# Reordered opening loads and conversions, and a last-tile finish spread over four PSUM banks

A Trainium2 kernel in raw Bass, reviewed for correctness before it was run.

## The reference

~~~python
import numpy as np
import jax
import jax.numpy as jnp
def _softmax(x, axis=-1):
    return jax.nn.softmax(x, axis=axis)
def _gelu(x):
    return jax.nn.gelu(x, approximate=True)
def _silu(x):
    return jax.nn.silu(x)
def _sigmoid(x):
    return jax.nn.sigmoid(x)
def _layernorm(x, axis=-1, eps=1e-05):
    m = jnp.mean(x, axis=axis, keepdims=True)
    v = jnp.var(x, axis=axis, keepdims=True)
    return (x - m) / jnp.sqrt(v + eps)
def _scatter_add(tgt, idx, src, axis=0):
    return tgt.at[idx].add(src)
def _segment_sum(src, seg, n):
    return jax.ops.segment_sum(src, seg, n)
kernel_name = 'mk_cond_resid_d4_seqx_r4_aca9e0'
def setup_inputs(seed: int=0):
    np.random.seed(seed)
    _w = jnp.asarray
    def _rec_inputs():
        import jax
        import jax.numpy as jnp
        _rk = jax.random.key(seed)
        x = -7.109e-05 + 0.9999 * jax.random.normal(jax.random.fold_in(_rk, 1), (64, 64, 512), jnp.float32)
        _lenS = 64 - jax.random.randint(jax.random.fold_in(_rk, 7), (64,), 0, max(1, 64 // 4) + 1, jnp.int32)
        _lenS2 = 64 - jax.random.randint(jax.random.fold_in(_rk, 8), (64,), 0, max(1, 64 // 4) + 1, jnp.int32)
        itok_B_1_198 = jax.random.randint(jax.random.fold_in(_rk, 11), (64,), 1, 199, jnp.int32)
        itok_B_0_7 = jax.random.randint(jax.random.fold_in(_rk, 12), (64,), 0, 8, jnp.int32)
        fside_8xS_0 = -0.00162727 + 0.0609077 * jax.random.normal(jax.random.fold_in(_rk, 13), (8, 64), jnp.float32)
        return (x, itok_B_1_198, itok_B_0_7, fside_8xS_0)
    x, itok_B_1_198, itok_B_0_7, fside_8xS_0 = _rec_inputs()
    def _L0_cond_setup():
        import jax, jax.numpy as jnp
        import numpy as np
        B, C, T = (128, 64, 512)
        S, D = (200, 64)
        key = jax.random.key(seed)
        k1, k2, k3 = jax.random.split(key, 3)
        x = jax.random.normal(k1, (B, C, T), dtype=jnp.float32)
        conditions = jax.random.randint(k2, (B,), 0, S, dtype=jnp.int64)
        weights = jax.random.normal(k3, (S, C, D), dtype=jnp.float32) / jnp.sqrt(jnp.float32(C))
        return {'x': x, 'conditions': conditions, 'weights': weights}
    _L0_cond_all = _L0_cond_setup()
    _L0_cond_in = {k: v for k, v in _L0_cond_all.items() if k in ('weights',)}
    del _L0_cond_all
    def _L1_cond_setup():
        import jax, jax.numpy as jnp
        import numpy as np
        B, C, D, T, N_SUBJECTS = (128, 64, 64, 512, 8)
        key = jax.random.key(seed)
        kx, ks, kw = jax.random.split(key, 3)
        x = jax.random.normal(kx, (B, C, T), dtype=jnp.float32)
        subjects = jax.random.randint(ks, (B,), 0, N_SUBJECTS, dtype=jnp.int64)
        weights = jax.random.normal(kw, (N_SUBJECTS, C, D), dtype=jnp.float32) * (1.0 / C ** 0.5)
        return {'x': x, 'subjects': subjects, 'weights': weights}
    _L1_cond_all = _L1_cond_setup()
    _L1_cond_in = {k: v for k, v in _L1_cond_all.items() if k in ('weights',)}
    del _L1_cond_all
    def _L2_cond_setup():
        import jax, jax.numpy as jnp
        import numpy as np
        B, C, T = (64, 64, 512)
        D, N = (64, 8)
        key = jax.random.key(seed)
        k_x, k_s, k_w, k_b = jax.random.split(key, 4)
        scale = 1.0 / np.sqrt(C)
        x = jax.random.normal(k_x, (B, C, T), dtype=jnp.float32)
        subjects = jax.random.randint(k_s, (B,), 0, N, dtype=jnp.int64)
        weights = jax.random.normal(k_w, (N, C, D), dtype=jnp.float32) * scale
        bias = jax.random.normal(k_b, (N, D), dtype=jnp.float32) * scale
        return {'x': x, 'subjects': subjects, 'weights': weights, 'bias': bias}
    _L2_cond_all = _L2_cond_setup()
    _L2_cond_in = {k: v for k, v in _L2_cond_all.items() if k in ('weights',)}
    del _L2_cond_all
    def _L3_cond_setup():
        import jax, jax.numpy as jnp
        import numpy as np
        def _lora_linear(x, W, A, B, adapter_indices):
            base = jnp.einsum('bsd,df->bsf', x, W)
            Ai = A[adapter_indices]
            Bi = B[adapter_indices]
            lora = jnp.einsum('bsr,brf->bsf', jnp.einsum('bsd,bdr->bsr', x, Ai), Bi)
            return base + lora
        key = jax.random.key(seed)
        ks = jax.random.split(key, 10)
        H, I, N, R = (512, 2048, 8, 16)
        B, S = (4, 512)
        std_h = 1.0 / np.sqrt(H)
        std_i = 1.0 / np.sqrt(I)
        x = jax.random.normal(ks[0], (B, S, H), dtype=jnp.float32)
        adapter_indices = jax.random.randint(ks[1], (B,), 0, N, dtype=jnp.int32)
        Wg = jax.random.normal(ks[2], (H, I), dtype=jnp.float32) * std_h
        Wu = jax.random.normal(ks[3], (H, I), dtype=jnp.float32) * std_h
        Wd = jax.random.normal(ks[4], (I, H), dtype=jnp.float32) * std_i
        Ag = jax.random.normal(ks[5], (N, H, R), dtype=jnp.float32) * std_h
        Bg = jnp.zeros((N, R, I), dtype=jnp.float32) + 0.01
        Au = jax.random.normal(ks[6], (N, H, R), dtype=jnp.float32) * std_h
        Bu = jnp.zeros((N, R, I), dtype=jnp.float32) + 0.01
        Ad = jax.random.normal(ks[7], (N, I, R), dtype=jnp.float32) * std_i
        Bd = jnp.zeros((N, R, H), dtype=jnp.float32) + 0.01
        return {'x': x, 'Wg': Wg, 'Wu': Wu, 'Wd': Wd, 'Ag': Ag, 'Bg': Bg, 'Au': Au, 'Bu': Bu, 'Ad': Ad, 'Bd': Bd, 'adapter_indices': adapter_indices}
    _L3_cond_all = _L3_cond_setup()
    _L3_cond_in = {k: v for k, v in _L3_cond_all.items() if k in ('Wg', 'Wu', 'Wd', 'Ag', 'Bg', 'Au', 'Bu', 'Ad', 'Bd')}
    del _L3_cond_all
    return {'x': x, 'itok_B_1_198': itok_B_1_198, 'itok_B_0_7': itok_B_0_7, 'fside_8xS_0': fside_8xS_0, 'L0_cond_weights': _L0_cond_in['weights'], 'L1_cond_weights': _L1_cond_in['weights'], 'L2_cond_weights': _L2_cond_in['weights'], 'L3_cond_Wg': _L3_cond_in['Wg'], 'L3_cond_Wu': _L3_cond_in['Wu'], 'L3_cond_Wd': _L3_cond_in['Wd'], 'L3_cond_Ag': _L3_cond_in['Ag'], 'L3_cond_Bg': _L3_cond_in['Bg'], 'L3_cond_Au': _L3_cond_in['Au'], 'L3_cond_Bu': _L3_cond_in['Bu'], 'L3_cond_Ad': _L3_cond_in['Ad'], 'L3_cond_Bd': _L3_cond_in['Bd']}
def reference(x, itok_B_1_198, itok_B_0_7, fside_8xS_0, L0_cond_weights, L1_cond_weights, L2_cond_weights, L3_cond_Wg, L3_cond_Wu, L3_cond_Wd, L3_cond_Ag, L3_cond_Bg, L3_cond_Au, L3_cond_Bu, L3_cond_Ad, L3_cond_Bd):
    import jax
    import jax.numpy as jnp
    def _L0_cond_ref(x, conditions, weights):
        import jax, jax.numpy as jnp
        import numpy as np
        B, C, T = (128, 64, 512)
        S, D = (200, 64)
        w = weights[conditions]
        return jnp.einsum('bct,bcd->bdt', x, w)
    def _L1_cond_ref(x, subjects, weights):
        import jax, jax.numpy as jnp
        import numpy as np
        B, C, D, T, N_SUBJECTS = (128, 64, 64, 512, 8)
        w = weights[subjects]
        out = jnp.einsum('bct,bcd->bdt', x, w)
        return out
    def _L2_cond_ref(x, subjects, weights, bias):
        import jax, jax.numpy as jnp
        import numpy as np
        B, C, T = (64, 64, 512)
        D, N = (64, 8)
        w = weights[subjects]
        b = bias[subjects]
        out = jnp.einsum('bct,bcd->bdt', x, w)
        out = out + b[:, :, None]
        return out
    def _L3_cond_ref(x, Wg, Wu, Wd, Ag, Bg, Au, Bu, Ad, Bd, adapter_indices):
        import jax, jax.numpy as jnp
        import numpy as np
        def _lora_linear(x, W, A, B, adapter_indices):
            base = jnp.einsum('bsd,df->bsf', x, W)
            Ai = A[adapter_indices]
            Bi = B[adapter_indices]
            lora = jnp.einsum('bsr,brf->bsf', jnp.einsum('bsd,bdr->bsr', x, Ai), Bi)
            return base + lora
        gate = _lora_linear(x, Wg, Ag, Bg, adapter_indices)
        up = _lora_linear(x, Wu, Au, Bu, adapter_indices)
        h = jax.nn.silu(gate) * up
        return _lora_linear(h, Wd, Ad, Bd, adapter_indices)
    x = x + _L0_cond_ref(x, itok_B_1_198, L0_cond_weights)
    x = x + _L1_cond_ref(x, itok_B_0_7, L1_cond_weights)
    x = x + _L2_cond_ref(x, itok_B_0_7, L2_cond_weights, fside_8xS_0)
    x = x + _L3_cond_ref(x, L3_cond_Wg, L3_cond_Wu, L3_cond_Wd, L3_cond_Ag, L3_cond_Bg, L3_cond_Au, L3_cond_Bu, L3_cond_Ad, L3_cond_Bd, itok_B_0_7)
    return x
_drawn_inputs = setup_inputs
def setup_inputs(seed=0):
    import zlib
    import numpy as np
    out = dict(_drawn_inputs(seed))
    spreads = {'L3_cond_Bg': (0.009999999776482582, 0.6),
     'L3_cond_Bu': (0.009999999776482582, 0.6),
     'L3_cond_Bd': (0.009999999776482582, 0.6)}
    factors = {}
    for name, (base, spread) in spreads.items():
        noise = np.random.default_rng([zlib.crc32(name.encode()), seed]).standard_normal(out[name].shape)
        drawn = base * np.exp(spread * noise) if base else spread * noise
        out[name] = jnp.asarray(drawn.astype(out[name].dtype))
    for name, factor in factors.items():
        out[name] = (out[name] * factor).astype(out[name].dtype)
    return out
~~~

## The kernel before

This version passed the check below.

Parts that the change does not touch are left out, as marked.

~~~python
from contextlib import ExitStack
import concourse.bass as bass
from concourse import mybir
F32 = mybir.dt.float32
F32R = mybir.dt.float32r
I32 = mybir.dt.int32
U32 = mybir.dt.uint32
ALU = mybir.AluOpType
ACT = mybir.ActivationFunctionType
P = 128
SAMPLES, C, T = 64, 64, 512
ADAPTERS, RANK = 8, 16
HIDDEN = 2048
KC = T // P
BLOCKS = HIDDEN // P
PAIRS = SAMPLES // 2
HALVES = 2
HPAIRS = PAIRS // HALVES
TP = 4
TILES = HPAIRS // TP
TOK = TP * P
STEPS = BLOCKS * TILES
BODY = 2 * TILES
TURNS = STEPS // BODY
CHUNKS = ((0, 512), (512, 1024), (1024, 1536), (1536, 1664))
WCOLS = CHUNKS[-1][1]
GATE, UP, DOWN, ADOWN = (lo for lo, _ in CHUNKS)
NCH = len(CHUNKS)
ACH = 2
ADAPTERS_IN = -1
FIRST_BLOCK = ((), (), (0, 1), (2, 3))
CONV = ACH + NCH * BLOCKS
DB = TP + 1
BCH = 4
BCOLS = BLOCKS * 2 * P // BCH
def cond_resid_kernel(nc, x, subject, adapter, w0_rows, w1_rows, w2_rows, bias_t, w_all, a_all, b_rows, bd_rows, out):
    b_table = nc.dram_tensor("b_table", (2 * P * BLOCKS, 2 * P), F32).ap()
    e_table = nc.dram_tensor("e_table", (ADAPTERS * C, C), F32).ap()
    x3_next = nc.dram_tensor("x3_next", (HPAIRS, P, T), F32).ap()
    with ExitStack() as ctx:
        def sb(name, shape, dt=F32):
            return ctx.enter_context(nc.sbuf_tensor(name, shape, dt))
        def bank(name):
            return ctx.enter_context(nc.psum_tensor(name, [P, 512], F32))
        def sem(name):
            return ctx.enter_context(nc.semaphore(name))
# ... lines 47 to 174 left out
        bdown_mm = sem("bdown_mm")
        y_add = sem("y_add")
        idx_next = sem("idx_next")
        may_gather = sem("may_gather")
        block = ctx.enter_context(nc.Block())
        def conv(half, blk, c):
            if isinstance(blk, int) and blk == ADAPTERS_IN:
                return CONV * half + NCH + c + 1
            if isinstance(blk, int) and blk == 0:
                return CONV * half + c + 1
            return blk * NCH + (CONV * half + ACH + c + 1)
        def raw_loads(half, blk, c):
            if c >= ACH:
                return blk + (BLOCKS * half + 1)
            if isinstance(blk, int) and blk <= 0:
                return (BLOCKS + 1) * half + (2 if blk == ADAPTERS_IN else 1)
            return blk + ((BLOCKS + 1) * half + 2)
        def silus(n): return n + 1
        def hs(n): return n + 1
        def downs(n): return n + 1
        def adds(n): return n + 1
        def comb(q):
            return q + (TILES + 1 - HPAIRS)
        def layer_in(j, first_half):
            if first_half:
                tail = slice((TILES - 1) * TOK, TILES * TOK)
                return xt_hi[:, j, tail], xt_lo[:, j, tail]
            return xn_hi[:, :], xn_lo[:, :]
        def lows(q):
            if isinstance(q, int) and q < HPAIRS:
                return q // 2 + 1
            return q + (HPAIRS // 2 - HPAIRS + 1)
        ua_parts = [(xn_hi[:, :], xn_lo[:, :]), (ya_hi[:, :], ya_lo[:, :])]
        def tile_banks(t):
            if t == 0:
                return pg + pu, pg, pu
            return [px, pv, pd[0], pd[1]], [px, pv], [px, pv]
        finish_banks = [pd[0], pd[1], pv, pd[0]]
        def combination_bank(e):
            return pd[0] if isinstance(e, int) and 2 < e <= TILES else px
        OPENING = (("comb_in", 0), ("comb_out", 0), ("b", 0), ("x", 0), ("b", 1), ("w", 0), ("b", 2),
                   ("comb_in", 1), ("w", ADAPTERS_IN), ("comb_out", 1), ("b", 3), ("layer", 0),
                   ("transpose", 0), ("x", 1), ("comb_in", 2), ("products", 0), ("comb_out", 2), ("select", 0))
        EARLY = TILES - 1
        @block.sync
        def _(sp):
            def load_raw(half, blk, c):
                lo, hi = CHUNKS[c]
                if not isinstance(blk, int):
                    src = w_all[bass.ds(blk, 1), :, lo:hi].rearrange("a p n -> (a p) n")
                elif blk == ADAPTERS_IN:
                    src = a_all[:, lo:hi]
                else:
                    src = w_all[blk, :, lo:hi]
                sp.dma_start(w_raw[:, lo:hi], src).then_inc(raw_in[c], 16)
            def load_x(t):
                src = x[2 * TP * t:2 * TP * (t + 1)].rearrange("(q s) c t -> (s c) q t", s=2)
                sp.dma_start(acc[:, TP * t:TP * (t + 1), :], src).then_inc(x_in[t], 16)
            def load_b(j):
                sp.dma_start(b_raws[j], b_rows[:, j * BCOLS:(j + 1) * BCOLS]).then_inc(b_in[j], 16)
            def store_b(j):
                sp.wait_ge(b_lo_done, j + 1)
                table = b_table.rearrange("(g p k) n -> g p (k n)", g=2, k=BLOCKS)
                for part in range(2):
                    sp.dma_start(table[part, :, j * BCOLS:(j + 1) * BCOLS],
                                 b_parts[j][part].bitcast(F32)).then_inc(b_out[j], 16)
            def load_xn(q, slot):
                src = (x[2 * q:2 * q + 2] if isinstance(q, int) else x[bass.ds(q * 2, 2)])
                sp.dma_start(xn[:, slot, :], src.rearrange("s c t -> (s c) t")).then_inc(xn_in[slot], 16)
            sp.dma_start(ea_four[0], w1_rows.rearrange("(j p) n -> p j n", p=P)).then_inc(e0_in, 16)
            sp.dma_start(eb_four[0], w2_rows.rearrange("(j p) n -> p j n", p=P)).then_inc(e0_in, 16)
            sp.dma_start(ints[:, 0, :], subject.partition_broadcast(P)).then_inc(ints_in, 16)
            sp.dma_start(ints[:, 1, :], adapter.partition_broadcast(P)).then_inc(ints_in, 16)
            for s in range(2):
                sp.dma_start(bias_src[s * C:(s + 1) * C, :], bias_t).then_inc(ints_in, 16)
            load_b(0)
            load_x(0)
            load_b(1)
            sp.wait_ge(e_add, 1)
            sp.dma_start(e_table.rearrange("(j p) n -> p j n", p=P), e_sum[:, :, :]).then_inc(e_out, 16)
            load_b(2)
            sp.wait_ge(e_tile_in[0], 2 * TP * 16)
            load_b(3)
            for c in range(NCH):
                load_raw(0, 0, c)
            for c in range(ACH):
                sp.wait_ge(w_done, conv(0, 0, c))
                load_raw(0, ADAPTERS_IN, c)
            sp.dma_start(silu[:, :], bd_rows).then_inc(bdn_in, 16)
            load_x(1)
            for j in range(BCH):
                store_b(j)
            load_x(2)
            for c in range(ACH, NCH):
                sp.wait_ge(w_done, conv(0, 0, c))
                load_raw(0, 1, c)
            sp.wait_ge(e_sum_done, TILES)
            load_x(3)
            sp.wait_ge(bd_done, TILES)
            load_xn(HPAIRS, 0)
            load_xn(HPAIRS + 1, 1)
            def store_y(half, t):
                first = 2 * TP * (half * TILES + t)
                sp.wait_ge(y_add, half * HPAIRS + TP * (t + 1))
                sp.dma_start(out[first:first + 2 * TP].rearrange("(q s) c t -> (s c) q t", s=2),
                             acc[:, TP * t:TP * (t + 1), :]).then_inc(y_out[t], 16)
            def store_last_pairs(half):
                for q in range(HPAIRS - TP, HPAIRS):
                    first = 2 * (half * HPAIRS + q)
                    sp.wait_ge(y_add, half * HPAIRS + q + 1)
                    sp.dma_start(out[first:first + 2].rearrange("s c t -> (s c) t"), acc[:, q, :]
                                 ).then_inc(y_out[TILES - 1], 16)
            def load_x3(t):
                sp.wait_ge(y_out[t], 16)
                sp.dma_start(acc[:, TP * t:TP * (t + 1), :],
                             x3_next[TP * t:TP * (t + 1)].rearrange("q p t -> p q t")).then_inc(x3_in[t], 16)
            def after_conversion(half, i, k, last):
                blk = i * 2 + k // TILES
                if isinstance(i, int) and i == 0 and k < TILES:
# ... lines 294 to 296 left out
                for c in chunks:
                    if not last:
                        sp.wait_ge(w_done, conv(half, blk + 1, c))
                        load_raw(half, blk + 2, c)
                    elif half + 1 < HALVES:
# ... lines 302 to 304 left out
                        else:
                            sp.wait_ge(w_done, conv(half + 1, 0, c))
                            load_raw(half + 1, ADAPTERS_IN if c < ACH else 1, c)
            def body(half, i, last):
                for k in range(BODY):
                    blk = i * 2 + (k // TILES)
# ... lines 311 to 333 left out
            for half in range(HALVES):
                for c in range(ACH):
                    sp.wait_ge(w_done, conv(half, ADAPTERS_IN, c))
                    load_raw(half, 1, c)
                body(half, 0, False)
# ... lines 339 to 356 left out
        def _(gp):
# ... lines 358 to 384 left out
            def gather_b(half, m, parity, slot):
                for j in range(TP):
# ... lines 387 to 390 left out
                    ).then_inc(b_got_in[slot], 16)
            def comb_in(e):
                gp.wait_ge(e_hi_done, e + 1)
                gp.tensor_tensor(et_lo[:, 0:1, :], em_one[:, :, :], et_hi[:, 0:1, :], ALU.subtract)
# ... lines 395 to 397 left out
                gp.tensor_tensor(e_sum[:, 0:1, :], ea_one[:, :, 0:C], eb_one[:, :, :], ALU.add
                                 ).then_inc(e_sum_done, 1)
            def comb_out(e):
                gp.wait_ge(bd_hi_done, e)
                gp.tensor_tensor(bd_lo[:, 0:1, :], em_one[:, :, :], bd_hi[:, 0:1, :], ALU.subtract
# ... lines 403 to 418 left out
            def half_start(half):
# ... lines 420 to 423 left out
                if half:
                    gp.wait_ge(up_mm, half * STEPS)
                else:
                    for j in range(BCH):
# ... lines 428 to 436 left out
            def early_steps(half):
                for t in range(EARLY):
                    if half == 0 and t + 2 < TILES:
                        split_odd(t + 2)
                    step_lo(t % 2, half * STEPS + t)
                    gp.wait_ge(up_mm, half * STEPS + t + 1)
                    m = t + 2
                    if m == TILES:
# ... lines 445 to 453 left out
            def pair_work(i, k):
# ... lines 455 to 468 left out
                elif c == 2:
                    split_x(q, 0, xn[:, slot, :], False)
                    comb_out(e)
            def body(half, i, last, start=0):
                for k in range(start, BODY):
                    n = i * BODY + (half * STEPS + k)
# ... lines 475 to 497 left out
        def _(act):
            def copy(dst, src):
                return act.activation(dst, src, ACT.Copy)
            def comb_in(e, n):
                act.wait_ge(e_t_done, e + 1)
                if not (isinstance(e, int) and e == 0):
                    act.wait_ge(e_mm, e)
                copy(et_hi[:, 0:n, :], (em_four if n == TP else em_one)[:, 0:n, :])
                copy(eb_hi[:, 0:n, :], eb_four[e] if n == TP else eb_one[:, :, :]).then_inc(e_hi_done, 1)
            def comb_out(e, n, layers):
                act.wait_ge(e_masked, e)
                if not (isinstance(layers, int) and layers == 0):
# ... lines 510 to 562 left out
            def step_hi(n, slot, first=False):
                act.wait_ge(h_done, hs(n + 1))
                if not first:
                    act.wait_ge(down_mm, downs((n - 1) * DB))
                copy(h_hi[:, slot, :], h[:, :]).then_inc(h_hi_done, 1)
            def v_high(half, t):
                cols = slice(t * TOK, (t + 1) * TOK)
                act.wait_ge(v_masked, half * TILES + t + 1)
                act.wait_ge(up_mm, (half + 1) * STEPS - TILES + t + 1)
                copy(u[:, 0, cols], vacc[:, cols]).then_inc(v_hi_done, 1)
            def pair_work(i, k):
# ... lines 574 to 585 left out
            def first_block(half, k):
                for c in FIRST_BLOCK[k]:
                    act.wait_ge(a_mm, 2 * TILES * (half + 1))
                    if half and c >= ACH:
                        act.wait_ge(down_mm, downs(half * STEPS * DB))
                    w_high(half, 1, c, 1)
            def early_steps(half):
                for t in range(EARLY):
# ... lines 594 to 604 left out
                    if half == 0 and t < 2:
                        pair_work(0, t)
            def body(half, i, last, start=0):
                first = isinstance(i, int) and i == 0
                for k in range(start, BODY):
# ... lines 610 to 620 left out
                    elif not (last and (slot == 1 and half + 1 == HALVES)):
                        act.wait_ge(down_mm, downs((n - c) * DB))
                        if last and slot == 1:
                            w_high(half + 1, 0, c, 0)
# ... lines 625 to 633 left out
            for half in range(HALVES):
                if half:
                    for c in range(ACH):
                        act.wait_ge(up_mm, half * STEPS)
                        w_high(half, ADAPTERS_IN, c, 1)
                    transpose(half, 0)
# ... lines 640 to 648 left out
        def _(dve):
# ... lines 650 to 654 left out
            def masked(dst, src, n):
                return dve.tensor_tensor(
                    dst[:, 0:n, :].rearrange("p j (s d) -> p j s d", s=2),
                    src.unsqueeze(2).to_broadcast([P, n, 2, C]),
                    half_mask[:, :].unsqueeze(1).unsqueeze(3).to_broadcast([P, n, 2, C]), ALU.mult)
            def comb_in(e):
                if e == 0:
                    dve.wait_ge(e0_in, 2 * 16)
                else:
                    dve.wait_ge(e_tile_in[e - 1], 2 * TP * 16)
                if e >= 2:
                    dve.wait_ge(bd_done, e - 1)
# ... lines 667 to 681 left out
            def comb_in_one(e):
                dve.wait_ge(e_in, (e - TILES) * 2 * 16)
                dve.wait_ge(bd_done, e - 1)
                masked(em_one, ea_one[:, :, C:2 * C], 1).then_inc(e_t_done, 1)
            def comb_out(e, n):
                dve.wait_ge(e_mm, e + 1)
                dve.wait_ge(e_sum_done, e + 1)
                dve.tensor_tensor(e_sum[:, 0:n, :], combination_bank(e)[:, 0:n * C].rearrange("p (j d) -> p j d", j=n),
                                  e_sum[:, 0:n, :], ALU.add).then_inc(e_add, 1)
                if not (isinstance(e, int) and e == 0):
                    dve.wait_ge(e_add, e + 1)
# ... lines 693 to 702 left out
            def add_layer(q, dst, psum, bias_col):
                dve.wait_ge(layer_mm, q + 1)
                dve.scalar_tensor_tensor(out=dst, in0=psum[:, :], scalar=bias_col, in1=dst,
                                         op0=ALU.add, op1=ALU.add).then_inc(layer_add, 1)
            def transpose(half, t):
                g = half * TILES + t
# ... lines 709 to 730 left out
            def select(half, t):
# ... lines 732 to 735 left out
                if half:
                    dve.wait_ge(bdown_mm, (half - 1) * HPAIRS + TP * (t + 1))
                dve.wait_ge(sel_mm, (g + 1) * TP)
                for m, psum in enumerate(tile_banks(t)[2]):
# ... lines 740 to 744 left out
            def opening(events):
                for what, m in events:
# ... lines 747 to 754 left out
                    elif what == "x":
                        for j in (0, 2):
                            q = m * TP + j
                            hi, lo = layer_in(j, True)
                            dve.wait_ge(lx_hi, q + 1)
                            dve.tensor_tensor(lo, acc[:, q, :], hi, ALU.subtract).then_inc(lx_lo_v, 1)
                    elif what == "layer":
                        for j in range(TP):
# ... lines 763 to 795 left out
            def block_numbers():
# ... lines 797 to 802 left out
                link(dve.tensor_scalar(p_f[:, 2:3], p_int[:, 3:4], float(P), None, ALU.mult))
                link(dve.tensor_tensor(p_f[:, 3:4], p_f[:, 2:3], p_int[:, 4:5], ALU.add))
                link(dve.tensor_scalar(p_f[:, 2:3], p_f[:, 3:4], float(BLOCKS), None, ALU.mult))
                dve.tensor_scalar(idx_b0[:, :], pair_ad[:, :], float(RANK * BLOCKS), p_f[:, 2:3],
                                  ALU.mult, ALU.add).then_inc(idx_done, 1)
            def tables():
                link(dve.memset(pattern[:, :, :], 0.0))
# ... lines 810 to 814 left out
                for a in range(ADAPTERS):
                    link(dve.tensor_scalar((bias_n if a else bias)[:, :], pair_ad[:, :], float(a),
                                           bias_src[:, a:a + 1], ALU.is_equal, ALU.mult))
                    if a:
                        link(dve.tensor_tensor(bias[:, :], bias[:, :], bias_n[:, :], ALU.add))
            def step_h(n, slot, first=False):
                dve.wait_ge(up_mm, n + 1)
                dve.wait_ge(silu_done, silus(n + 1))
                if not first:
                    dve.wait_ge(h_lo_done, n)
                dve.tensor_tensor(h[:, :], silu[:, :], pu[slot][:, :], ALU.mult).then_inc(h_done, 1)
            def v_low(half, t):
                cols = slice(t * TOK, (t + 1) * TOK)
                dve.wait_ge(v_hi_done, half * TILES + t + 1)
                dve.tensor_tensor(u[:, 1, cols], vacc[:, cols], u[:, 0, cols], ALU.subtract).then_inc(v_done, 1)
            def v_mask(half, t):
                cols = slice(t * TOK, (t + 1) * TOK)
                first = 2 * (half * HPAIRS + t * TP)
                dve.wait_ge(down_add, adds(((half + 1) * STEPS - TILES + t + 1) * DB))
                v3 = vacc[:, cols].rearrange("p (s c) -> p s c", c=C)
                dve.tensor_tensor(
                    v3, v3, onehot[:, first:first + 2 * TP].unsqueeze(2).to_broadcast([P, 2 * TP, C]),
                    ALU.mult).then_inc(v_masked, 1)
            def finish(half, t):
                for j in range(TP):
                    q = t * TP + j
                    dve.wait_ge(bdown_mm, half * HPAIRS + q + 1)
                    dve.tensor_tensor(acc[:, q, :], finish_banks[j][:, :], acc[:, q, :], ALU.add).then_inc(y_add, 1)
            def add_down(n, t, results=range(DB)):
                for b in results:
                    dve.wait_ge(down_mm, downs(n * DB + (b + 1)))
                    if b == 2:
                        dst, psum = vacc[:, t * TOK:(t + 1) * TOK], pv
                    else:
                        j = b if b < 2 else b - 1
                        dst, psum = acc[:, t * TP + j, :], pd[j % 2]
                    dve.tensor_tensor(dst, psum[:, :], dst, ALU.add).then_inc(down_add, 1)
            def pair_work(i, k):
                c, slot = k % TILES, k // TILES
                q = i * 2 + (HPAIRS + slot)
                e = comb(q)
                if c == 1:
                    comb_in_one(e)
                elif c == 2:
                    comb_out(e, 1)
                elif c == 3:
                    dve.wait_ge(lx_lo_p, lows(q))
                    add_layer(q, xn[:, slot, :], px,
                              bias[:, q:q + 1] if isinstance(q, int) else bias[:, bass.ds(q, 1)])
            def early_steps(half):
                for t in range(EARLY):
                    if half == 0:
                        opening((("layer", t + 1),))
                        if t + 2 < TILES:
                            opening((("x", t + 2),))
                    step_h(half * STEPS + t, t % 2, first=half * STEPS + t == 0)
                    transpose(half, t + 1)
                    if half == 0 and t + 3 <= TILES:
                        comb_in(t + 3)
                    selectors(half, t + 1, (0, 1))
                    products(half, t + 1)
                    if t == 0:
                        dve.wait_ge(v_zero, 1 + half * TILES)
                    add_down(half * STEPS + t, t, range(DB - 1))
                    selectors(half, t + 1, (2, 3))
                    add_down(half * STEPS + t, t, (DB - 1,))
                    select(half, t + 1)
                    if half == 0 and t + 3 <= TILES:
                        comb_out(t + 3, TP)
                    for c in FIRST_BLOCK[t]:
                        w_low(half, 1, c, 1)
                    if half == 0 and t < 2:
                        pair_work(0, t)
            def body(half, i, last, start=0):
                first = isinstance(i, int) and i == 0
                for k in range(start, BODY):
                    n = i * BODY + (half * STEPS + k)
                    c, slot = k % TILES, k // TILES
                    blk = i * 2 + slot
                    if last and k > TILES:
                        v_low(half, k - TILES - 1)
                        finish(half, k - TILES - 1)
                    if not (last and k == BODY - 1):
                        step_h(n + 1, (k + 1) % 2)
                    if k >= start + (1 if start else 0):
                        add_down(n, c)
                    if last and slot == 1:
                        v_mask(half, c)
                    if first and slot == 0:
                        if k >= EARLY:
                            for ch in FIRST_BLOCK[k]:
                                w_low(half, 1, ch, 1)
                    elif not last or slot == 0:
                        w_low(half, blk + 1, c, 1 - slot)
                    elif half + 1 < HALVES:
                        w_low(half + 1, 0, c, 0)
                    if half == 0:
                        pair_work(i, k)
            opening(OPENING[:1])
            block_numbers()
            opening(OPENING[1:2])
            tables()
            opening(OPENING[2:])
            dve.wait_ge(bdn_hi_done, 1)
            dve.tensor_tensor(bdn_lo[:, :], silu[:, :], bdn_hi[:, :], ALU.subtract).then_inc(bdn_done, 1)
            dve.wait_ge(b_lo_done, BCH)
            dve.memset(vacc[:, :], 0.0).then_inc(v_zero, 1)
            dve.sem_inc(h_done, 1)
            dve.sem_inc(down_add, 1)
            for half in range(HALVES):
                if half:
                    for c in range(ACH):
                        w_low(half, ADAPTERS_IN, c, 1)
                    transpose(half, 0)
                    v_low(half - 1, TILES - 1)
                    selectors(half, 0, (0, 1))
                    products(half, 0)
                    finish(half - 1, TILES - 1)
                    selectors(half, 0, (2, 3))
                    select(half, 0)
                early_steps(half)
                body(half, 0, False, start=EARLY - 1)
                with dve.Fori(1, TURNS - 1) as i:
                    body(half, i, False)
                body(half, TURNS - 1, True)
            v_low(HALVES - 1, TILES - 1)
            finish(HALVES - 1, TILES - 1)
        @block.tensor
        def _(pe):
            def split_product(psum, w_parts, x_parts, chunks=1, close=True, fresh=True):
                done = 0
                for c in range(chunks):
                    for wi, xi in ((0, 0), (0, 1), (1, 0)):
                        ins = pe.matmul(psum, w_parts[wi](c), x_parts[xi](c), start=(fresh and done == 0),
                                        stop=(close and done == 3 * chunks - 1))
                        done += 1
                return ins
            def combine(e, n):
                pe.wait_ge(e_lo_done, e + 1)
                for j in range(n):
                    ins = split_product(combination_bank(e)[:, j * C:(j + 1) * C],
                                        [lambda c, w=w: w[:, j, :] for w in (et_hi, et_lo)],
                                        [lambda c, w=w: w[:, j, :] for w in (eb_hi, eb_lo)])
                ins.then_inc(e_mm, 1)
            def layer(q, j, psum, first_half):
                hi, lo = layer_in(j, first_half)
                pe.wait_ge(lx_lo_v if first_half and q % 2 == 0 else lx_lo_p, lows(q))
                split_product(psum[:, :], [lambda c: bd_hi[:, j, :], lambda c: bd_lo[:, j, :]],
                              [lambda c: hi, lambda c: lo]).then_inc(layer_mm, 1)
            def layers(t):
                pe.wait_ge(bd_done, t + 1)
                for j in range(TP):
                    layer(t * TP + j, j, layer_bank[j], True)
            def transpose(half, t):
                g = half * TILES + t
# ... lines 970 to 973 left out
                for c, psum in enumerate(tile_banks(t)[0]):
                    for j in range(TP):
                        ins = pe.transpose(psum[:, j * P:(j + 1) * P],
                                           acc[:, t * TP + j, c * P:(c + 1) * P], ident[:, :])
                    ins.then_inc(tr_mm, 1)
            def products(half, t):
                g = half * TILES + t
                cols = slice(t * TOK, (t + 1) * TOK)
                pe.wait_ge(w_done, conv(half, ADAPTERS_IN, ACH - 1))
                for m, psum in enumerate(tile_banks(t)[1]):
                    for c in range(KC):
# ... lines 985 to 1004 left out
            def hidden(half, m, n, t, wslot, slot, blk, loads, selections=0):
# ... lines 1006 to 1008 left out
                if not (isinstance(n, int) and n % STEPS == 0):
                    pe.wait_ge(*((silu_done, silus(n - 1)), (h_done, hs(n - 1)))[m])
                split_product(psum[:, :],
                              [lambda c, w=w: w[:, wslot, base + c * P:base + (c + 1) * P] for w in (w_hi, w_lo)],
                              [lambda c, s=s: s[:, c, cols] for s in (xt_hi, xt_lo)],
# ... lines 1014 to 1023 left out
            def down(half, n, wslot, slot, blk, next_tile=None):
                pe.wait_ge(h_lo_done, n + 1)
                pe.wait_ge(w_done, conv(half, blk, NCH - 1))
                for b in range(DB):
                    if b == 0:
                        pe.wait_ge(down_add, adds(n * DB))
                    elif b > 2:
                        pe.wait_ge(down_add, adds(n * DB + (b - 2)))
                    if next_tile is not None and b == 2:
                        pe.wait_ge(ua_done, (half * TILES + next_tile + 1) * 2)
                    if next_tile is not None and b == DB - 1:
                        pe.wait_ge(down_add, adds(n * DB + 3))
                        select(half, next_tile, range(TP - 2))
                    if b == 2:
                        ins = split_product(pv[:, :],
                                            [lambda c, w=w: w[:, wslot, ADOWN:ADOWN + P] for w in (w_hi, w_lo)],
                                            [lambda c, s=s: s[:, slot, :] for s in (h_hi, h_lo)])
                    else:
                        j = b if b < 2 else b - 1
                        ins = split_product(pd[j % 2][:, :],
                                            [lambda c, s=s: s[:, slot, j * P:(j + 1) * P] for s in (h_hi, h_lo)],
                                            [lambda c, w=w: w[:, wslot, DOWN:DOWN + T] for w in (w_hi, w_lo)])
                    ins.then_inc(down_mm, 1)
                if next_tile is not None:
                    select(half, next_tile, range(TP - 2, TP))
            def finish(half, t):
                pe.wait_ge(v_done, half * TILES + t + 1)
                for j in range(TP):
                    q = t * TP + j
                    if j == TP - 1:
                        pe.wait_ge(y_add, half * HPAIRS + t * TP + 1)
                    split_product(finish_banks[j][:, :],
                                  [lambda c, m=m: u[:, m, q * P:(q + 1) * P] for m in range(2)],
                                  [lambda c, w=w: w[:, :] for w in (bdn_hi, bdn_lo)]
                                  ).then_inc(bdown_mm, 1)
            def opening(events):
                for what, m in events:
                    if what == "comb_out":
                        if m:
                            pe.wait_ge(e_add, m)
                        if m == 2:
                            pe.wait_ge(layer_add, TP)
                        combine(m, TP)
                    elif what == "layer":
                        layers(m)
                    elif what == "transpose":
                        transpose(0, m)
                    elif what == "products":
                        products(0, m)
                    elif what == "select":
                        select(0, m)
            def early_steps(half):
                g0, n0 = half * TILES, half * STEPS
                for t in range(EARLY):
                    n = n0 + t
                    step = (half, n, t, 0, t % 2, 0, (n // 2 + 1) * TP * 16, (g0 + t + 1) * 2)
                    hidden(step[0], 0, *step[1:])
                    if t:
                        pe.wait_ge(down_add, adds(n * DB))
                    if half == 0:
                        if t == 0:
# ... lines 1085 to 1091 left out
                    if half == 0 and t + 3 <= TILES:
                        pe.wait_ge(down_add, adds(n * DB + 4))
                        combine(t + 3, TP)
            def pair_work(i, k):
                c, slot = k % TILES, k // TILES
                q = i * 2 + (HPAIRS + slot)
                if c == 2:
                    pe.wait_ge(layer_add, q)
                    combine(comb(q), 1)
                elif c == 3:
                    pe.wait_ge(e_add, comb(q) + 1)
                    pe.wait_ge(bd_done, comb(q))
                    layer(q, 0, px, False)
            def body(half, i, last, start=0):
                for k in range(start, BODY):
                    n = i * BODY + (half * STEPS + k)
                    slot = k // TILES
                    m = k + 1
                    nxt = (half, n + 1, m % TILES, (m // TILES) % 2, m % 2, i * 2 + m // TILES,
                           i * (BODY * TP * 8) + ((half * STEPS + m) // 2 + 1) * TP * 16,
                           (half * TILES + TILES) * 2 if start and k == start else 0)
                    if not (last and k == BODY - 1):
                        hidden(nxt[0], 0, *nxt[1:])
                    if last and k > TILES:
                        pe.wait_ge(down_add, adds(n * DB))
                        finish(half, k - TILES - 1)
                    if not (last and k == BODY - 1):
                        hidden(nxt[0], 1, *nxt[1:])
                    if last and k > TILES:
                        pe.wait_ge(y_add, half * HPAIRS + TP * (k - TILES))
                    if not (start and k == start):
                        down(half, n, slot, k % 2, i * 2 + slot)
                    if half == 0:
                        pair_work(i, k)
            pe.wait_ge(consts, 3)
            pe.sem_inc(down_mm, 1)
            opening(OPENING)
            for half in range(HALVES):
                if half:
                    pe.wait_ge(silu_done, silus(half * STEPS))
                    pe.wait_ge(h_done, hs(half * STEPS))
                    transpose(half, 0)
                    products(half, 0)
                    pe.wait_ge(down_add, adds(half * STEPS * DB))
                    finish(half - 1, TILES - 1)
                    select(half, 0)
                    pe.wait_ge(y_add, half * HPAIRS)
                    pe.wait_ge(layer_add, PAIRS)
                early_steps(half)
                body(half, 0, False, start=EARLY - 1)
                with pe.Fori(1, TURNS - 1) as i:
                    body(half, i, False)
                body(half, TURNS - 1, True)
            pe.wait_ge(down_add, adds(HALVES * STEPS * DB))
            finish(HALVES - 1, TILES - 1)
def kernel(x, itok_B_1_198, itok_B_0_7, fside_8xS_0, L0_cond_weights, L1_cond_weights, L2_cond_weights,
           L3_cond_Wg, L3_cond_Wu, L3_cond_Wd, L3_cond_Ag, L3_cond_Bg, L3_cond_Au, L3_cond_Bu,
           L3_cond_Ad, L3_cond_Bd):
    import numpy as np
    import concourse.bacc as bacc
    from concourse.bass_utils import run_bass_kernel_spmd
    def a(v):
        return np.asarray(v)
    def by_block(w):
        return a(w).reshape(KC, P, BLOCKS, P).transpose(2, 1, 0, 3).reshape(BLOCKS, P, KC * P)
    def adapters_in(w):
        return a(w).reshape(ADAPTERS, KC, P, RANK).transpose(2, 1, 0, 3).reshape(P, KC * P)
    def adapters_out(w):
        return a(w).reshape(P, BLOCKS, 1, P)
    def with_transposed(w):
        return np.concatenate([a(w), a(w).transpose(0, 2, 1)], axis=2).reshape(-1, 2 * C)
    arrays = {
        "x": a(x),
# ... lines 1165 to 1180 left out
    t = {name: nc.dram_tensor(name, v.shape, mybir.dt.from_np(v.dtype), kind="ExternalInput").ap()
         for name, v in arrays.items()}
    out = nc.dram_tensor("out", (SAMPLES, C, T), F32, kind="ExternalOutput").ap()
# ... lines 1184 to 1188 left out
~~~

## The change

The change shortens both ends of the kernel. At the start, the first weight block is loaded and converted earlier, and the adapter-table chunks are spaced behind the combination-table store and the first row gathers, so that critical transfers get the DMA engines first. At the end, the finish of the next-to-last tile moves behind the last down projection. The last two finishes then rotate over `px`, `pv` and both `pd` banks, so that TensorE runs ahead of VectorE's additions.

~~~diff
--- before.py
+++ after.py
@@ -209,12 +209,13 @@
             if t == 0:
                 return pg + pu, pg, pu
             return [px, pv, pd[0], pd[1]], [px, pv], [px, pv]
         finish_banks = [pd[0], pd[1], pv, pd[0]]
+        last_banks = [px, pv, pd[0], pd[1]]
         def combination_bank(e):
             return pd[0] if isinstance(e, int) and 2 < e <= TILES else px
-        OPENING = (("comb_in", 0), ("comb_out", 0), ("b", 0), ("x", 0), ("b", 1), ("w", 0), ("b", 2),
-                   ("comb_in", 1), ("w", ADAPTERS_IN), ("comb_out", 1), ("b", 3), ("layer", 0),
+        OPENING = (("comb_in", 0), ("comb_out", 0), ("b", 0), ("x", 0), ("w", 0), ("b", 1),
+                   ("comb_in", 1), ("b", 2), ("comb_out", 1), ("w", ADAPTERS_IN), ("layer", 0), ("b", 3),
                    ("transpose", 0), ("x", 1), ("comb_in", 2), ("products", 0), ("comb_out", 2), ("select", 0))
         EARLY = TILES - 1
         @block.sync
         def _(sp):
@@ -248,16 +249,17 @@
             for s in range(2):
                 sp.dma_start(bias_src[s * C:(s + 1) * C, :], bias_t).then_inc(ints_in, 16)
             load_b(0)
             load_x(0)
-            load_b(1)
+            for c in range(NCH):
+                load_raw(0, 0, c)
             sp.wait_ge(e_add, 1)
             sp.dma_start(e_table.rearrange("(j p) n -> p j n", p=P), e_sum[:, :, :]).then_inc(e_out, 16)
+            load_b(1)
+            sp.wait_ge(e_tile_in[0], TP * 16)
             load_b(2)
             sp.wait_ge(e_tile_in[0], 2 * TP * 16)
             load_b(3)
-            for c in range(NCH):
-                load_raw(0, 0, c)
             for c in range(ACH):
                 sp.wait_ge(w_done, conv(0, 0, c))
                 load_raw(0, ADAPTERS_IN, c)
             sp.dma_start(silu[:, :], bd_rows).then_inc(bdn_in, 16)
@@ -834,13 +836,13 @@
                 v3 = vacc[:, cols].rearrange("p (s c) -> p s c", c=C)
                 dve.tensor_tensor(
                     v3, v3, onehot[:, first:first + 2 * TP].unsqueeze(2).to_broadcast([P, 2 * TP, C]),
                     ALU.mult).then_inc(v_masked, 1)
-            def finish(half, t):
+            def finish(half, t, banks=finish_banks):
                 for j in range(TP):
                     q = t * TP + j
                     dve.wait_ge(bdown_mm, half * HPAIRS + q + 1)
-                    dve.tensor_tensor(acc[:, q, :], finish_banks[j][:, :], acc[:, q, :], ALU.add).then_inc(y_add, 1)
+                    dve.tensor_tensor(acc[:, q, :], banks[j][:, :], acc[:, q, :], ALU.add).then_inc(y_add, 1)
             def add_down(n, t, results=range(DB)):
                 for b in results:
                     dve.wait_ge(down_mm, downs(n * DB + (b + 1)))
                     if b == 2:
@@ -890,14 +892,19 @@
                 for k in range(start, BODY):
                     n = i * BODY + (half * STEPS + k)
                     c, slot = k % TILES, k // TILES
                     blk = i * 2 + slot
-                    if last and k > TILES:
+                    very_last = last and half == HALVES - 1 and k == BODY - 1
+                    if last and k > TILES and not very_last:
                         v_low(half, k - TILES - 1)
                         finish(half, k - TILES - 1)
                     if not (last and k == BODY - 1):
                         step_h(n + 1, (k + 1) % 2)
-                    if k >= start + (1 if start else 0):
+                    if very_last:
+                        add_down(n, c, range(DB - 2))
+                        v_low(half, c - 1)
+                        add_down(n, c, range(DB - 2, DB))
+                    elif k >= start + (1 if start else 0):
                         add_down(n, c)
                     if last and slot == 1:
                         v_mask(half, c)
                     if first and slot == 0:
@@ -936,10 +943,11 @@
                 body(half, 0, False, start=EARLY - 1)
                 with dve.Fori(1, TURNS - 1) as i:
                     body(half, i, False)
                 body(half, TURNS - 1, True)
+            finish(HALVES - 1, TILES - 2, last_banks)
             v_low(HALVES - 1, TILES - 1)
-            finish(HALVES - 1, TILES - 1)
+            finish(HALVES - 1, TILES - 1, last_banks)
         @block.tensor
         def _(pe):
             def split_product(psum, w_parts, x_parts, chunks=1, close=True, fresh=True):
                 done = 0
@@ -1045,15 +1053,19 @@
                                             [lambda c, w=w: w[:, wslot, DOWN:DOWN + T] for w in (w_hi, w_lo)])
                     ins.then_inc(down_mm, 1)
                 if next_tile is not None:
                     select(half, next_tile, range(TP - 2, TP))
-            def finish(half, t):
+            def finish(half, t, banks=finish_banks):
                 pe.wait_ge(v_done, half * TILES + t + 1)
                 for j in range(TP):
                     q = t * TP + j
-                    if j == TP - 1:
+                    if banks is finish_banks and j == TP - 1:
                         pe.wait_ge(y_add, half * HPAIRS + t * TP + 1)
-                    split_product(finish_banks[j][:, :],
+                    elif banks is last_banks and t == TILES - 1:
+                        pe.wait_ge(y_add, half * HPAIRS + q - TP + 1)
+                    elif banks is last_banks and j:
+                        pe.wait_ge(down_add, adds((half + 1) * STEPS * DB - DB + j + 2))
+                    split_product(banks[j][:, :],
                                   [lambda c, m=m: u[:, m, q * P:(q + 1) * P] for m in range(2)],
                                   [lambda c, w=w: w[:, :] for w in (bdn_hi, bdn_lo)]
                                   ).then_inc(bdown_mm, 1)
             def opening(events):
@@ -1111,14 +1123,14 @@
                            i * (BODY * TP * 8) + ((half * STEPS + m) // 2 + 1) * TP * 16,
                            (half * TILES + TILES) * 2 if start and k == start else 0)
                     if not (last and k == BODY - 1):
                         hidden(nxt[0], 0, *nxt[1:])
-                    if last and k > TILES:
+                    if last and k > TILES and not (half == HALVES - 1 and k == BODY - 1):
                         pe.wait_ge(down_add, adds(n * DB))
                         finish(half, k - TILES - 1)
                     if not (last and k == BODY - 1):
                         hidden(nxt[0], 1, *nxt[1:])
-                    if last and k > TILES:
+                    if last and k > TILES and not (half == HALVES - 1 and k == BODY - 1):
                         pe.wait_ge(y_add, half * HPAIRS + TP * (k - TILES))
                     if not (start and k == start):
                         down(half, n, slot, k % 2, i * 2 + slot)
                     if half == 0:
@@ -1141,10 +1153,10 @@
                 body(half, 0, False, start=EARLY - 1)
                 with pe.Fori(1, TURNS - 1) as i:
                     body(half, i, False)
                 body(half, TURNS - 1, True)
-            pe.wait_ge(down_add, adds(HALVES * STEPS * DB))
-            finish(HALVES - 1, TILES - 1)
+            for t in (TILES - 2, TILES - 1):
+                finish(HALVES - 1, t, last_banks)
 def kernel(x, itok_B_1_198, itok_B_0_7, fside_8xS_0, L0_cond_weights, L1_cond_weights, L2_cond_weights,
            L3_cond_Wg, L3_cond_Wu, L3_cond_Wd, L3_cond_Ag, L3_cond_Bg, L3_cond_Au, L3_cond_Bu,
            L3_cond_Ad, L3_cond_Bd):
     import numpy as np
~~~

## The check

The check is the build for the chip, then a run in the instruction-level simulator with its race detector on. The run must end, and the outputs must be finite and agree with the reference within bounds. The ways it can end:

A. it passes
B. a data race: two accesses to the same memory (SBUF, PSUM or DRAM) that nothing orders, a PSUM bank conflict among them
C. a semaphore race: a wait that different increments can meet, or an increment or clear that is not ordered with a wait and can change what the wait sees
D. deadlock or hang: instructions wait on each other for ever, whether the build finds the cycle, the simulator stops, or the run times out
E. NaN or inf turns up in an output or on the way
F. wrong values: finite, but they differ from the reference by more than the check allows
G. a read of memory that was never written or still holds another tile's data, or an access out of bounds
H. the build refuses the kernel: no space, an operand or instruction that the hardware rules do not allow, or a check of the builder such as low-precision accumulation
I. the chip stops the program with an error

## The review, before the run

**Tail, PSUM banks.** For half 1, k = 7, n = 127, TensorE now skips the early finish and the `y_add` wait and goes straight to `down`.
- `b == 0` waits for `adds(n * DB)`, which covers every earlier read of `pd` and `pv` by `add_down`. The finish at k = 6 was already closed by its own `y_add` wait of 24.
- `finish(1, 2, last_banks)` first waits for `v_done >= 7`. VectorE issues that `v_low` after results 0 to 2 of step 127.
- j = 0 uses `px`, whose last readers in half 1 are the early-step selections. TensorE has already waited on those through `u_done`.
- j = 1, 2, 3 wait for `adds(640 - 5 + j + 2)`, that is `adds(638)`, `adds(639)` and `adds(640)`. These mean results b = 2 (`pv`), b = 3 (`pd[0]`) and b = 4 (`pd[1]`) have been read. Each matches its bank.
- `finish(1, 3, last_banks)` waits for `y_add >= 25 + j`. That is exactly the addition of q = 8 + j, which read the same bank.

**Tail, deadlock and data.** VectorE runs results 0–2, `v_low(1, 2)`, results 3–4, `v_mask(1, 3)`, `finish(1, 2)`, `v_low(1, 3)`, `finish(1, 3)`. `down` needs none of the later ones.
- `v_high(1, 2)` needs `v_masked >= 7` from k = 6 and `up_mm >= 127`. Neither depends on the moved work.
- `v_mask(1, 3)` waits for `adds(640)`, so all five additions are in.
- `bdown_mm` still counts q in order, and so does `y_add`. The stores of tile 2 and of the last pairs keep valid thresholds.
- Columns of `u`, `vacc` and `acc` are disjoint between tiles 2 and 3.

**Opening order.** TensorE's subsequence of `OPENING` is unchanged. `("w", 0)` still precedes `("w", ADAPTERS_IN)`, so `conv` values 1–4 and then 5–6 hold.
- `load_raw(0, 0, c)` is issued before the `e_add` wait, so block 0 has no circular dependency.
- `load_b(1)` needs only `e_add >= 1`, from `comb_out` 0. `load_b(3)` and the adapter loads stay behind the full gather count, as `comb_in` 1 does. No cycle appears.
- `w_raw` is now written earlier. An alias with the opening tables would be a race, but the allocations are not shown. Nothing visible suggests one.

**Semaphore counts on DMA: the weakest place.** The new line is `sp.wait_ge(e_tile_in[0], TP * 16)`, a wait for 64. VectorE's `dve.wait_ge(e_tile_in[e - 1], 2 * TP * 16)` shows the full count is 128. That is presumably eight gathers of 16: four of the first operand and four of the second, read from `e_table`.

The author evidently means "the first four have landed". Nothing visible makes the second four wait for the first. The `e_table` gathers need `e_out`, and SP issues that store before this wait, so the wait does not hold them back either.

Increments of both groups can therefore be in flight while SP waits for 64. Three early gathers and one late one reach 64 as well as the intended four. The Trainium skill's DMA page says completion is not first-in-first-out, and that DMAs in flight on one semaphore can pass an intermediate threshold before the expected one has landed.

`load_b(2)` uses the wait only for pacing, so no wrong data follows. The ambiguity itself is still a semaphore race. The other visible DMA waits are for complete counts, on a semaphore per slot, tile or chunk: `raw_in[c]`, `x_in[t]`, `b_in[j]`, `xn_in[slot]`. The new wait breaks that discipline. It would be safe only if the hidden gpsimd lines wait between the two groups, or if the detector orders one queue's completions.

**Numerics and shapes.** The arithmetic is the same. Each finish product opens its own bank with `start`, and all banks are `[P, 512]` float32.

Chances: A 0.32, B 0.06, C 0.54, D 0.03, E 0.01, F 0.01, G 0.02, H 0.01, I 0.00.

Forecast: C

## The result

The version failed with a semaphore race.

~~~text
SemaphoreRace: Pool (I-441) increments semaphore 133:e_tile_in0 from 64 to 80 and is not ordered after SP (I-68)'s wait for it >= 64, which can be met by Pool (I-428) (incremented it to 16), Pool (I-431) (incremented it to 32), Pool (I-434) (incremented it to 48), Pool (I-437) (incremented it to 64) and also by Pool (I-431) (incremented it to 32), Pool (I-434) (incremented it to 48), Pool (I-437) (incremented it to 64) and this update: on hardware the wait may pass after either.
~~~

## The repair

A later version passed the same check. Against the failing version:

~~~diff
--- before.py
+++ after.py
@@ -249,19 +249,18 @@
             for s in range(2):
                 sp.dma_start(bias_src[s * C:(s + 1) * C, :], bias_t).then_inc(ints_in, 16)
             load_b(0)
             load_x(0)
             for c in range(NCH):
                 load_raw(0, 0, c)
             sp.wait_ge(e_add, 1)
             sp.dma_start(e_table.rearrange("(j p) n -> p j n", p=P), e_sum[:, :, :]).then_inc(e_out, 16)
             load_b(1)
-            sp.wait_ge(e_tile_in[0], TP * 16)
             load_b(2)
             sp.wait_ge(e_tile_in[0], 2 * TP * 16)
             load_b(3)
             for c in range(ACH):
                 sp.wait_ge(w_done, conv(0, 0, c))
                 load_raw(0, ADAPTERS_IN, c)
             sp.dma_start(silu[:, :], bd_rows).then_inc(bdn_in, 16)
             load_x(1)
             for j in range(BCH):
~~~

## Why

The fault is one new line in the sync stream, between two loads of adapter-table chunks:

`sp.wait_ge(e_tile_in[0], TP * 16)`

With `TP = 4` this waits for 64. VectorE's wait on the same semaphore, `dve.wait_ge(e_tile_in[e - 1], 2 * TP * 16)`, and the next wait in the sync stream, `sp.wait_ge(e_tile_in[0], 2 * TP * 16)`, both ask for 128. At 16 per DMA, 128 is eight increments. The value 64 is therefore a half-way mark inside one batch.

The tool lists the increments in Pool order: I-428 to 16, I-431 to 32, I-434 to 48, I-437 to 64, then I-441 from 64 to 80. SP's wait (I-68) is met by the first four. It is also met by I-431, I-434, I-437 "and this update", which leaves out I-428. If the first gather is still in flight when the fifth completes, the semaphore reaches 64 with a different four. The wait cannot tell the two sets apart.

Two orders would have removed the choice. The fifth increment could have come only after SP had passed its wait, or the first four could have been known complete before the fifth started. The message states that the first is absent: I-441 "is not ordered after SP (I-68)'s wait". It also finds that I-441's increment can stand in for I-428's, so the second is absent too.

The sync stream agrees. SP issues the store to `e_table` with `.then_inc(e_out, 16)` before it reaches the wait. If the later gathers read that table, the store landing releases them whether or not SP has passed 64. The gather lines are left out, so which operand each Pool instruction fetches is not shown. The numbers step by three up to I-437 and then by four to I-441, so an extra Pool instruction may sit there. If it is a wait, the message shows that it does not close the gap.

The repair deletes that one line. `load_b(2)` now follows `load_b(1)` directly. The remaining waits shown on `e_tile_in[0]` ask for 128, which needs all eight increments, so no subset can meet them.

This is a cure, because the ambiguous wait no longer exists. Nothing needed it for data: `load_b(2)` copies `b_rows` into `b_raws[2]` and uses no gathered row. In the version before the change, `load_b(2)` also ran with no gather wait in front of it, right after the store to `e_table`, and that version passed.

The rest of the change stays in the repaired version, which passed: the new `OPENING` order, the earlier `load_raw(0, 0, c)`, `last_banks`, and the moved finishes with their `y_add` and `down_add` waits. None of it has to do with this failure.

The evidence does not settle whether the deleted wait bought any time.

## On a chip

On a chip the wait can pass on the wrong four gathers, since the Trainium skill's DMA page says that DMAs sharing a semaphore can reach a threshold before the expected one has landed. The visible code uses this wait only to pace `load_b(2)`, and the repaired version passes with no wait there, so the likely effect is a chunk load issued earlier than planned and not wrong data. No chip run is shown.

## The review in hindsight

The review was right in letter and cause. The deciding step was to set the new threshold against the full count: "a wait for 64" beside 128. It then asked whether anything held the second four gathers back until the first four had landed. Its example, "Three early gathers and one late one reach 64 as well as the intended four", is the alternative set in the tool message. It also saw that the `e_out` store is issued before the wait and so cannot help.

One sentence is loose: "The other visible DMA waits are for complete counts, on a semaphore per slot, tile or chunk". Several DMA waits ask for running totals on a reused semaphore. One is `dve.wait_ge(e_in, (e - TILES) * 2 * 16)`, which grows with `e`. For such a wait, the thing to check is that every DMA on the semaphore that is not counted is held until the wait has passed or until the counted ones are known complete. That test separates it from the new wait better than the word "complete" does. The slip did not affect the forecast.

## What to carry to other kernels

When a change adds a wait on a DMA semaphore, compare its threshold with the total of all increments from DMAs that can have been issued on that semaphore by that point. A threshold inside a batch does not mean that the first DMAs have landed, because any subset that adds up to it will do. This holds even when the wait only paces other work: the race detector rejected it here. Wait for the whole batch with the next batch held back, give each part its own semaphore, or, where no data depends on it, leave the pacing wait out.
